# A change to a kernel

A Trainium2 kernel in Tile. Each change is traced through the code before it is run; then its result is given, and at the end why.

## The inputs

From the reference program:

~~~python
kernel_name = 'mk_adaln_ffn_d2_seqx_r8_82e8f0'
~~~

The reference program's inputs, by name, type and shape:

~~~text
x: float32 [8, 128, 512]
itok_B_0_7: int32 [8]
itok_B_3_7: int32 [8]
L0_cond_W: float32 [512, 512]
L0_cond_Wr: float32 [8, 512]
L0_cond_A: float32 [8, 16, 512]
L0_cond_B: float32 [8, 512, 16]
L0_ffn_qweight_gu: uint32 [64, 2752]
L0_ffn_qzeros_gu: uint32 [4, 344]
L0_ffn_scales_gu: float32 [4, 2752]
L0_ffn_g_idx_gu: int32 [512]
L0_ffn_qweight_down: uint32 [172, 512]
L0_ffn_qzeros_down: uint32 [10, 64]
L0_ffn_scales_down: float32 [10, 512]
L0_ffn_g_idx_down: int32 [1376]
L1_cond_weight: float32 [8, 512, 512]
L1_ffn_ln_w: float32 [512]
L1_ffn_gate_w: float32 [1792, 512]
L1_ffn_up_w: float32 [1792, 512]
L1_ffn_down_w: float32 [512, 1792]
~~~

## The kernel

This version passes the check below. Parts that the changes do not touch are left out, as marked.

~~~python
from contextlib import ExitStack
import numpy as np
import concourse.bacc as bacc
import concourse.bass as bass
import concourse.tile as tile
from concourse import mybir
from concourse._compat import with_exitstack
from concourse.bass_utils import run_bass_kernel_spmd
from concourse.engine_type import EngineType
from concourse.masks import make_identity
F32 = mybir.dt.float32
F32R = mybir.dt.float32r
I32 = mybir.dt.int32
U32 = mybir.dt.uint32
U16 = mybir.dt.uint16
BF16 = mybir.dt.bfloat16
AF = mybir.ActivationFunctionType
ALU = mybir.AluOpType
P = 128
B, T, D = 8, 128, 512
NT = B * T
TB = 512
NTB = NT // TB
NWARM = 13
KC = D // P
E, R = 8, 16
LANG_BIAS = 5.0
SCALING = 2.0
RMS_EPS = 1e-5
INTER0 = 1376
NW = INTER0 // 8
NJ0 = 11
CH0 = [P] * 10 + [INTER0 - 10 * P]
NG_GU = 4
NG_D = 10
BLOCKS0 = [(0, 4), (4, 8), (8, 11)]
INTER1 = 1792
NJ1 = INTER1 // P
BLOCKS1 = [(0, 4), (4, 8), (8, 11), (11, 14)]
EPS = 2.0**-12
HSCALE = 1.0 - 2.0**-13
FAR = 2.0**12
LEAST, MOST = 2.0**-60, 2.0**60
NGOOD = KC + NJ0 + 3 * (2 * NJ0 + KC)
def network(tc: tile.TileContext, a, out, by_groups, flag=None):
    with ExitStack() as ctx:
        network_in(ctx, tc, a, out, by_groups, flag)
def network_in(ctx, tc, a, out, by_groups, flag):
    nc = tc.nc
    const = ctx.enter_context(tc.tile_pool(name="const", bufs=1, side="left"))
    psum = ctx.enter_context(tc.tile_pool(name="psum", bufs=4, space=bass.MemoryType.PSUM))
    def pair(name):
        return psum.tile([P, 2, 512], F32, tag="ps", name=name)
    def bank(name):
        return pair(name)[:, 0, :]
    def banks_of(name, n):
        some = [pair(name) for _ in range(n // 2)]
        return [x[:, i, :] for x in some for i in range(2)]
    xT = const.tile([P, KC, NT], F32, name="xT")
    a3 = [const.tile([P, KC, NT], F32R, name=f"a{i}") for i in range(2)]
    cond_stack, h_stack, w1_stack, ad_stack = (ExitStack() for _ in range(4))
    cp = cond_stack.enter_context(tc.tile_pool(name="cond", bufs=1, side="right"))
    def split(x, hld, scaled=False, low_on=None):
        hi, lo, di = hld
        nc.scalar.activation(hi, x, AF.Copy, scale=HSCALE)
        low = x if scaled else lo
        (low_on or nc.vector).tensor_tensor(low, x, hi.bitcast(F32), ALU.subtract)
        if scaled:
            nc.scalar.activation(lo, x, AF.Copy, scale=1.0 / EPS)
        else:
            low = lo.bitcast(F32)
        nc.vector.scalar_tensor_tensor(di, low, -1.0 / EPS, hi.bitcast(F32), ALU.mult, ALU.add)
    def products(banks, pairs):
        b0, b1 = banks
        n = len(pairs)
        for i, (w, r) in enumerate(pairs):
            nc.tensor.matmul(b1, lhsT=w[2], rhs=r[2], start=(i == 0), stop=(i == n - 1))
        for h in range(2):
            for i, (w, r) in enumerate(pairs):
                nc.tensor.matmul(
                    b0, lhsT=w[h], rhs=r[h], start=(h == 0 and i == 0), stop=(h == 1 and i == n - 1)
                )
    def behind(inst, other):
        info = mybir.DependencyInfo(mybir.DependencyClass.NoSync, mybir.DependencyReason.SCHED_ONLY)
        tc.add_manual_dep(inst.ins, other.ins.name, info, reason="order")
    def joined(out, banks, tmp, add=None):
        nc.scalar.activation(tmp, banks[1], AF.Copy, scale=-EPS)
        if add is not None:
            nc.gpsimd.tensor_tensor(tmp, tmp, add, ALU.add)
        nc.vector.scalar_tensor_tensor(out, banks[0], 1.0 + EPS, tmp, ALU.mult, ALU.add)
    xsrc = a["xT"].rearrange("(c p) t -> p c t", p=P)
    wa = cp.tile([P, KC, E + E * R], F32, name="wa")
    wT = cp.tile([P, KC, D], F32, name="wT")
    bT = cp.tile([P, D], F32, name="bT")
    g_idx = const.tile([P, KC + NJ0], I32, name="g_idx")
    ids = const.tile([P, 2, B], I32, name="ids")
    shifts = const.tile([P, 2], U16, name="shifts")
    def load_x(c, tb):
        cols = slice(tb * TB, (tb + 1) * TB)
        (nc.sync, nc.scalar)[c % 2].dma_start(out=xT[:, c, cols], in_=xsrc[:, c, cols])
    nc.sync.dma_start(out=wa, in_=a["WA"])
    for c in (1, 0, 3, 2):
        load_x(c, 0)
    for half, eng in enumerate((nc.sync, nc.scalar)):
        cs = slice(2 * half, 2 * half + 2)
        eng.dma_start(out=wT[:, cs, :], in_=a["WT"][:, cs, :])
# ... lines 107 to 114 left out
    ones = cp.tile([P, TB], BF16, name="ones")
    nc.vector.memset(ones, 1.0)
    idle = bank("idle")
    for _ in range(NWARM):
        nc.tensor.matmul(idle, lhsT=ones[:, :P], rhs=ones, start=True, stop=True)
    iota_p = const.tile([P, 1], I32, name="iota_p")
    nc.gpsimd.iota(iota_p, pattern=[[0, 1]], base=0, channel_multiplier=1)
    iota_e = const.tile([P, E], I32, name="iota_e")
    nc.gpsimd.iota(iota_e, pattern=[[1, E]], base=0, channel_multiplier=0)
    ident = const.tile([P, P], F32, name="ident")
    make_identity(nc, ident)
    eps = const.tile([P, 1], F32, name="eps")
    nc.gpsimd.memset(eps, RMS_EPS)
    ln_w = const.tile([P, KC], F32, name="ln_w")
    def in_range(dst, src, n, name):
        wrap = const.tile(list(src.shape), F32, name=f"wrap_{name}")
        nc.vector.tensor_scalar(wrap, src, 0.0, float(n), ALU.is_lt, ALU.mult)
        nc.vector.tensor_tensor(wrap, wrap, src, ALU.add)
        nc.vector.tensor_scalar(dst, wrap, 0.0, float(n - 1), ALU.max, ALU.min)
    idx = const.tile([P, KC + NJ0], I32, name="idx")
    row1 = const.tile([P, B], I32, name="row1")
    def indices():
        in_range(idx[:, :KC], g_idx[:, :KC], NG_GU, "gu")
        in_range(idx[:, KC:], g_idx[:, KC:], NG_D, "d")
        lora = const.tile([P, B], F32, name="lora")
        in_range(lora, ids[:, 1, :], E, "l1")
        nc.vector.scalar_tensor_tensor(
            row1, lora, float(P), iota_p.to_broadcast([P, B]), ALU.mult, ALU.add
        )
    def gather(dst, table, at):
        return nc.gpsimd.indirect_dma_start(
            out=dst,
            out_offset=None,
            in_=table,
            in_offset=bass.IndirectOffsetOnAxis(ap=at, axis=0),
        )
# ... lines 151 to 153 left out
        for i, ps in enumerate(banks_of("experts", TB // T // 2)):
# ... lines 155 to 167 left out
    def gated(tb, banks):
        nb = TB // T
        ct = lambda shape, name, dt=F32: cp.tile(shape, dt, tag=name, bufs=2, name=name)
# ... lines 171 to 173 left out
        for i, ps in enumerate(banks):
# ... lines 175 to 197 left out
        for i, ps in enumerate(banks):
# ... lines 199 to 206 left out
    def base_of(tb):
        got = banks_of("base", KC)
        for m in range(KC):
            for c in range(KC):
                nc.tensor.matmul(
                    got[m],
                    lhsT=wT[:, c, m * P : (m + 1) * P],
                    rhs=xT[:, c, tb * TB : (tb + 1) * TB],
                    start=(c == 0),
                    stop=False,
                )
        return got
    def low_rank(base, hg):
        pg = bank("hgT")
        for i in range(TB // T):
            nc.tensor.transpose(pg[:, i * T : (i + 1) * T], hg[:, i, :], ident)
        hgT = cp.tile([P, TB], F32, tag="hgT", bufs=2, name="hgT_sb")
        nc.scalar.copy(hgT, pg)
        for m in range(KC):
            nc.tensor.matmul(
                base[m], lhsT=bT[:, m * P : (m + 1) * P], rhs=hgT, start=False, stop=True
            )
    def nibble(dst, src, s):
        nc.vector.tensor_scalar(dst, src, 4 * s, 15, ALU.logical_shift_right, ALU.bitwise_and)
    def own_nibble(dst, src, k):
        nc.vector.tensor_scalar(
            dst, src, shifts[: dst.shape[0], k // 10 : k // 10 + 1], 15,
            ALU.logical_shift_right, ALU.bitwise_and,
        )
    def zeros_gu(zq, qz, s, j0, j1):
        w = CH0[j0] // 8
        dst = zq.rearrange("p a j (s i) -> p a j s i", s=8)[:, :, :, s, :]
        src = qz[:, s // 4, :, 16 * j0 : 16 * j0 + (j1 - j0) * w]
        nibble(dst, src.rearrange("p a (j i) -> p a j i", i=w), s % 4)
    def zeros_d(zq, qz, r):
        nibble(zq[:, :, r * P : (r + 1) * P], qz, r)
    def differences(dst, wq, zq):
        nc.vector.scalar_tensor_tensor(dst, wq, 1.0, zq, ALU.subtract, ALU.subtract)
    def quantised(dst, wq, zq, n):
        differences(
            dst.rearrange("p c (h n) -> p (c h) n", n=n), wq.rearrange("p c (h n) -> p (c h) n", n=n), zq
        )
    def by_groups_of_scales():
        gu_stack = ExitStack()
        gup = gu_stack.enter_context(tc.tile_pool(name="gup", bufs=1, side="left"))
        sc = const.tile([P, 2 * NJ0, NG_GU], F32, name="sc")
        scd = const.tile([P, KC, NG_D], F32, name="scd")
        qz = gup.tile([P, 2, 2 * KC, NW], U16, name="qz")
        qws, qwds, wqs, dqs, zqs, wds, h2 = {}, {}, {}, {}, {}, {}, {}
        queues = {"act": [], "dve": []}
        load = {"act": 0.0, "dve": 0.0}
        clock = [0.0]
        def load_qw(j0, j1):
            n0, n1 = 2 * P * j0, 2 * P * j0 + 2 * sum(CH0[j0:j1])
            t = gup.tile([P, KC, 4 * P], U16, tag="qw", bufs=2, name="qw")
            nc.sync.dma_start(out=t[:, :, : n1 - n0], in_=a["qw_gu"][:, :, n0:n1])
            for j in range(j0, j1):
                at = 2 * P * (j - j0)
                qws[j] = t[:, :, at : at + 2 * CH0[j]]
        pairs0 = [(j, min(j + 2, NJ0)) for j in range(0, NJ0, 2)]
        load_qw(*pairs0[0])
        nc.sync.dma_start(
            out=qz.rearrange("p h a w -> p (h a w)"), in_=a["qzb_gu"].partition_broadcast(P)
        )
        load_qw(*pairs0[1])
        nc.sync.dma_start(out=sc, in_=a["sc_gu_T"])
        nc.sync.dma_start(out=scd, in_=a["sc_d_T"])
        nc.sync.dma_start(out=ln_w, in_=a["ln_w"])
        qzd = gup.tile([P, NJ0, P], U16, name="qzd")
        nc.sync.dma_start(
            out=qzd.rearrange("p k n -> p (k n)"), in_=a["qzb_d"].partition_broadcast(P)
        )
        def charge(engine, us):
            load[engine] = max(load[engine], clock[0] - 0.3) + us
        def queue(engine, name, us, fn, first=False, at=0.0):
            q = queues[engine]
            q.insert(0 if first else len(q), (name, us, at, fn))
        def run(engine, i):
            name, us, _, fn = queues[engine].pop(i)
            charge(engine, us)
            fn()
        def pump(slack=0.4):
            for engine, q in queues.items():
                while load[engine] < clock[0] + slack:
                    now = max(load[engine], clock[0])
                    ready = [i for i, task in enumerate(q) if task[2] <= now]
                    if not ready:
                        break
                    run(engine, ready[0])
        def flush(name):
            for engine in ("act", "dve", "act", "dve"):
                while any(task[0] == name for task in queues[engine]):
                    run(engine, 0)
        def queue_zeros(j0, j1, name):
            w = CH0[j0]
            zq = gup.tile([P, 2 * KC, j1 - j0, w], U16, tag="zq", bufs=2, name="zq")
            for j in range(j0, j1):
                zqs[j] = zq[:, :, j - j0, :]
            for s in range(8):
                queue("dve", name, 0.1 + 0.06 * (j1 - j0), lambda s=s: zeros_gu(zq, qz, s, j0, j1))
        def queue_weights(j, name):
            n = CH0[j]
            wq = gup.tile([P, KC, 2 * n], U16, tag="wq", bufs=2, name="wq")
            dq = gup.tile([P, KC, 2 * n], F32R, tag="dq", bufs=4, name="dq")
# ... lines 311 to 319 left out
        def load_down(k0, k1):
            qwds[k0] = gup.tile([P, k1 - k0, D], U16, tag="qwd", bufs=2, name="qwd")
            nc.sync.dma_start(out=qwds[k0], in_=a["qw_d"][:, k0:k1, :])
        def queue_down(k0, k1, name):
            nk = k1 - k0
            wq = gup.tile([P, nk, D], U16, tag="wqd", bufs=1, name="wqd")
            zq = gup.tile([P, nk, D], U16, tag="zqd", bufs=1, name="zqd")
# ... lines 327 to 334 left out
            for k in range(k0, k1):
                wds[k] = hp.tile([P, D], F32R, tag="wd", bufs=4, name="wd")
# ... lines 337 to 341 left out
        ratio = const.tile([P, 2 * NJ0, NG_GU - 1], F32, name="ratio")
        ratio_d = const.tile([P, KC, NG_D - 1], F32, name="ratio_d")
        def ratios():
            for r, s in ((ratio, sc), (ratio_d, scd)):
                nc.vector.tensor_tensor(r, s[:, :, 1:], s[:, :, 1:], ALU.mult)
                nc.vector.tensor_scalar(r, r, LEAST**2, None, ALU.is_lt)
                nc.vector.tensor_tensor(r, r, s[:, :, 1:], ALU.add)
                nc.vector.reciprocal(r, r)
                nc.vector.tensor_tensor(r, r, s[:, :, :-1], ALU.mult)
        def rescale(ps, by):
            wide = ps.free_size() > 512
            cost = {"act": 1.12 if wide else 0.66, "dve": 1.2 if wide else 0.69}
            engine = min(cost, key=lambda e: max(load[e], clock[0]) + cost[e])
            charge(engine, cost[engine])
            if engine == "act":
                nc.scalar.activation(ps, ps, AF.Copy, scale=by)
            else:
                nc.vector.tensor_scalar(ps, ps, by, None, ALU.mult)
        def spent(n):
            clock[0] += 0.232 * n
        def gu_products(ps, j, half, c, tb):
            for i in range(2):
                nc.tensor.matmul(
                    ps,
                    lhsT=dqs[j][:, c, half, :],
                    rhs=a3[i][:, c, tb * TB : (tb + 1) * TB],
                    start=(c == 0 and i == 0),
                    stop=(i == 1),
                    skip_group_check=(c > 0),
                )
            spent(2)
        def gu_final(ps, j, half, sl, h, width):
            n = CH0[j]
            s = sc[:n, 2 * j + half, NG_GU - 1 :]
            if half == 0:
                charge("act", 0.1 + 0.001 * width)
                last_silu[0] = nc.scalar.activation(sl, ps, AF.Silu, scale=s)
            else:
                charge("dve", 0.15 + 0.00105 * width)
                nc.vector.scalar_tensor_tensor(h, ps, s, sl, ALU.mult, ALU.mult)
        def queue_split(j, h, hi, lo, width):
            us = 0.1 + 0.001 * width
            def low():
                nc.vector.tensor_tensor(lo, h, hi.bitcast(F32), ALU.subtract)
            def high():
                nc.scalar.activation(hi, h, AF.Copy, scale=HSCALE)
                queue("dve", f"h{j}", us, low, first=True, at=load["act"] + 0.3)
            queue("act", f"h{j}", us, high, first=True, at=clock[0] + 0.6)
        def h_tiles(j):
            n = CH0[j]
            sl = gup.tile([P, 2, TB], F32, tag="sl", bufs=2, name="sl")[:n]
            h = gup.tile([P, 2, TB], F32, tag="h", bufs=2, name="h")[:n]
            h2[j] = [hp.tile([P, 2, TB], F32R, tag=f"h{i}", bufs=4, name=f"h{i}")[:n] for i in range(2)]
            return sl, h
        def gate_up_pair(j0, j1):
            sums = {(j, half): pair(("gate", "up")[half])[: CH0[j]] for j in (j0, j1) for half in range(2)}
            tiles = {j: h_tiles(j) for j in (j0, j1)}
            for c in range(KC):
                for (j, half), ps in sums.items():
                    for tb in range(NTB):
                        gu_products(ps[:, tb], j, half, c, tb)
                    if c < KC - 1:
                        rescale(ps, ratio[: CH0[j], 2 * j + half, c : c + 1])
                    else:
                        sl, h = tiles[j]
                        gu_final(ps, j, half, sl, h, 1024)
                        if half == 1:
                            queue_split(j, h, *h2[j], 1024)
                    pump()
        def gate_up_one(j):
            sums = [pair(name)[: CH0[j]] for name in ("gate", "up")]
            sl, h = h_tiles(j)
            for c in range(KC):
                for tb in range(NTB):
                    for half, ps in enumerate(sums):
                        gu_products(ps[:, tb], j, half, c, tb)
                        if c < KC - 1:
                            rescale(ps[:, tb], ratio[: CH0[j], 2 * j + half, c : c + 1])
                        else:
                            gu_final(ps[:, tb], j, half, sl[:, tb], h[:, tb], TB)
                            if half == 1:
                                queue_split(j, h[:, tb], *(x[:, tb] for x in h2[j]), TB)
                        pump()
        def down(k0, k1):
            sums = [pair("down") for _ in range(KC)]
            last = k1 == NJ0
            for k in range(k0, k1):
                n = CH0[k]
                ends = k == k1 - 1
                group = min(k, NG_D - 1)
                def one(m, tb):
                    for i in range(2):
                        nc.tensor.matmul(
                            sums[m][:, tb],
                            lhsT=wds[k][:n, m * P : (m + 1) * P],
                            rhs=h2[k][i][:, tb],
                            start=(k == k0 and i == 0),
                            stop=(i == 1),
                            skip_group_check=(k > k0),
                        )
                    spent(2)
                def final(x, m, ps):
                    charge("dve", 0.15 + 0.00105 * ps.free_size())
                    nc.vector.scalar_tensor_tensor(x, ps, scd[:, m, group : group + 1], x, ALU.mult, ALU.add)
                if last and ends:
                    for tb in range(NTB):
                        for m in range(KC):
                            one(m, tb)
                            final(xT[:, m, tb * TB : (tb + 1) * TB], m, sums[m][:, tb])
                            pump()
                    continue
                for m in range(KC):
                    for tb in range(NTB):
                        one(m, tb)
                    if ends:
                        final(xT[:, m, :].rearrange("p (b t) -> p b t", b=2), m, sums[m])
                    elif min(k + 1, NG_D - 1) > group:
                        rescale(sums[m], ratio_d[:, m, k : k + 1])
                    pump()
        def split_condition(tb, base):
            cols = slice(tb * TB, (tb + 1) * TB)
            for m in range(KC):
                hi, lo = (x[:, m, cols] for x in a3)
                nc.scalar.activation(hi, base[m], AF.Copy, scale=HSCALE)
                nc.vector.tensor_tensor(lo, base[m], hi.bitcast(F32), ALU.subtract)
        def verdict():
            want = const.tile([P, KC + NJ0], I32, name="want")
# ... lines 469 to 471 left out
            good = const.tile([P, NGOOD], F32, name="good")
# ... lines 473 to 475 left out
            for name, op in (("least", ALU.min), ("most", ALU.max)):
                t = ends[name] = const.tile([P, ns], F32, name=name)
# ... lines 478 to 483 left out
            count = const.tile([P, 2], F32, name="count")
# ... lines 485 to 487 left out
        with tc.manual_schedule(engines={EngineType.PE, EngineType.DVE, EngineType.Activation}):
# ... lines 489 to 509 left out
            hp = h_stack.enter_context(tc.tile_pool(name="h0", bufs=1, side="right"))
# ... lines 511 to 543 left out
    def in_float32():
        gp_stack = ExitStack()
        work = pools["work"] = ctx.enter_context(tc.tile_pool(name="work", bufs=3, side="left"))
        gp = gp_stack.enter_context(tc.tile_pool(name="gp", bufs=1, side="left"))
        ax = gp.tile([P, KC, NT], F32, name="ax")
        for tb in range(NTB):
# ... lines 550 to 556 left out
        h0 = h_stack.enter_context(tc.tile_pool(name="h0", bufs=1, side="right")).tile([P, NJ0, NT], F32, name="h0")
        sg = gp.tile([P, KC, 2 * INTER0], F32, name="sg")
        qz = gp.tile([P, 2, 2 * KC, NW], U16, name="qz")
# ... lines 560 to 564 left out
        for j in range(NJ0):
            n = CH0[j]
            cols = slice(2 * P * j, 2 * P * j + 2 * n)
            qw, wq = (gp.tile([P, KC, 2 * n], U16, tag=x, bufs=2, name=x) for x in ("qw", "wq"))
            zq = gp.tile([P, 2 * KC, 1, n], U16, tag="zq", bufs=2, name="zq")
            w = gp.tile([P, KC, 2 * n], F32, tag="w", bufs=2, name="w")
# ... lines 571 to 576 left out
            for tb in range(NTB):
# ... lines 578 to 588 left out
                t = work.tile([P, TB], F32, tag="t0", bufs=2, name="t0")[:n]
# ... lines 590 to 592 left out
        with tc.tile_pool(name="gd", bufs=1, side="left") as gd:
            wd = gd.tile([P, NJ0, D], F32, name="wd")
            qzd = gd.tile([P, NJ0, P], U16, name="qzd")
            qwd = gd.tile([P, NJ0, D], U16, name="qwd")
            nc.sync.dma_start(out=qwd, in_=a["qw_d"])
            for k in range(NJ0):
# ... lines 599 to 602 left out
                wq, zq = (gd.tile([P, 1, D], U16, tag=x, bufs=2, name=x) for x in ("wq", "zq"))
                dq = gd.tile([P, D], F32, tag="dq", bufs=2, name="dq")
# ... lines 605 to 625 left out
        open_l1()
    w3, w1s, wgus, pools = {}, {}, {}, {}
    last_silu = [None]
    def load_w1(b):
        w1s[b] = pools["w1"].tile([P, KC * D], F32, tag="w1", bufs=3, name="w1")
        gather(w1s[b], a["w1"], row1[:, b : b + 1])
    def load_wgu(j):
        wgus[j] = pools["l1"].tile([P, KC, 2 * P], F32, tag="wgu", bufs=2, name="wgu")
        nc.sync.dma_start(out=wgus[j], in_=a["wgu1"][j])
    def prepare(j):
        raw = wgus.pop(j)
        w3[j] = []
        for half in range(2):
            t = [pools["l1"].tile([P, KC, P], F32R, tag=f"w{i}", bufs=4, name=f"w{i}") for i in range(3)]
            split(raw[:, :, half * P : (half + 1) * P], t, low_on=nc.gpsimd)
            w3[j].append(t)
        if j + 2 < NJ1:
            load_wgu(j + 2)
    def first_w1():
        pools["w1"] = w1_stack.enter_context(tc.tile_pool(name="w1", bufs=1, side="right"))
        for b in range(3):
            load_w1(b)
    def open_l1():
        if "work" not in pools:
            pools["work"] = ctx.enter_context(tc.tile_pool(name="work", bufs=3, side="left"))
        pools["l1"] = ctx.enter_context(tc.tile_pool(name="l1", bufs=1, side="left"))
        pools["ad"] = ad_stack.enter_context(tc.tile_pool(name="ad", bufs=1, side="left"))
        a3.append(pools["l1"].tile([P, KC, NT], F32R, name="a2"))
        for j in range(2):
            load_wgu(j)
    if by_groups:
        by_groups_of_scales()
    else:
        in_float32()
    h_stack.close()
    root = const.tile([P, 1], F32, name="root")
    behind(nc.scalar.activation(root, eps, AF.Sqrt), last_silu[0])
    prepare(0)
    prepare(1)
    work, ad = pools["work"], pools["ad"]
    def one_of_two(j, tb, n, half):
        cols = slice(tb * TB, (tb + 1) * TB)
        name = ("gate", "up")[half]
        sums = pair(name)[:n]
        banks = [sums[:, i, :] for i in range(2)]
        w = w3[j][half]
        products(banks, [([x[:, c] for x in w], [x[:, c, cols] for x in a3]) for c in range(KC)])
        t = work.tile([P, TB], F32, tag=f"t{half}", bufs=2, name=f"t{half}")[:n]
        joined(t, banks, t)
        if half == 0:
            last_silu[0] = nc.scalar.activation(t, t, AF.Silu)
        return t
    def gate_up(j, tb, n, out, between=None):
        gate = one_of_two(j, tb, n, 0)
        if between is not None:
            between()
        up = one_of_two(j, tb, n, 1)
        out = up if out is None else out
        nc.vector.tensor_tensor(out, gate, up, ALU.mult)
        return out
    last_root = [None]
    def adapt(b):
        ps = bank("adapt")
        wt = w1s.pop(b)
        for c in range(KC):
            nc.tensor.matmul(
                ps,
                lhsT=xT[:, c, b * T : (b + 1) * T],
                rhs=wt[:, c * D : (c + 1) * D],
                start=(c == 0),
                stop=(c == KC - 1),
            )
        sq = work.tile([P, D], F32, tag="t0", bufs=2, name="sq")
        ss = ad.tile([P, 1], F32, tag="ss", bufs=3, name="ss")
        nc.scalar.activation(sq, ps, AF.Square, accum_out=ss)
        last_root[0] = nc.scalar.activation(ss, ss, AF.Sqrt, bias=eps, scale=1.0 / D)
        nc.vector.reciprocal(ss, ss)
        nx = work.tile([P, D], F32, tag="t1", bufs=2, name="nx")
        nc.vector.tensor_scalar(nx, ps, ss, None, ALU.mult)
        return nx
    def normed(b, nx):
        pt = bank("nxT")
        for c in range(KC):
            nc.tensor.transpose(pt[:, c * T : (c + 1) * T], nx[:, c * P : (c + 1) * P], ident)
        raw = ad.tile([P, KC, T], F32, tag="raw", bufs=2, name="raw")
        nc.vector.tensor_tensor(
            raw,
            pt.rearrange("p (c t) -> p c t", c=KC),
            ln_w[:, :, None].to_broadcast([P, KC, T]),
            ALU.mult,
        )
        split(raw, [x[:, :, b * T : (b + 1) * T] for x in a3], scaled=True)
    prev = None
    for b in range(B):
        nx = adapt(b)
        if b + 3 < B:
            load_w1(b + 3)
        if prev is not None:
            normed(b - 1, prev)
        prev = nx
    behind(nc.scalar.activation(root, root, AF.Silu), last_root[0])
    h00 = gate_up(0, 0, P, None, between=lambda: normed(B - 1, prev))
    ad_stack.close()
    w1_stack.close()
    f1 = ctx.enter_context(tc.tile_pool(name="f1", bufs=1, side="right"))
    fh = ctx.enter_context(tc.tile_pool(name="fh", bufs=1, side="left"))
    d3, h3 = {}, {}
    def prepare_down(j):
        raw = f1.tile([P, D], F32, tag="wd", bufs=2, name="wd1")
        nc.sync.dma_start(out=raw, in_=a["wd1"][:, j, :])
        d3[j] = [f1.tile([P, D], F32R, tag=f"d{i}", bufs=4, name=f"d{i}") for i in range(3)]
        split(raw, d3[j], scaled=True, low_on=nc.gpsimd)
    def gate_up3(j, tb):
        h = h00 if (j, tb) == (0, 0) else gate_up(j, tb, P, None)
        h3[j, tb] = [fh.tile([P, TB], F32R, tag=f"h{i}", bufs=9, name=f"h{i}") for i in range(3)]
        split(h, h3[j, tb])
    def down(tb, j0, j1, last, hold):
        cols = slice(tb * TB, (tb + 1) * TB)
        b1 = banks_of("down1d", KC)
        b0 = banks_of("down1", KC)
        parts = [range(j0, j1 - 1), range(j1 - 1, j1)] if hold else [range(j0, j1)]
        def passes(ps, m, js, which):
            for i, (n, j) in enumerate((n, j) for n in which for j in js):
                nc.tensor.matmul(
                    ps[m],
                    lhsT=d3[j][n][:, m * P : (m + 1) * P],
                    rhs=h3[j, tb][n],
                    start=(i == 0 and js[0] == j0),
                    stop=(i == len(which) * len(js) - 1 and js[-1] == j1 - 1),
                )
        for js in parts:
            for m in range(KC):
                passes(b1, m, js, (2,))
            for m in range(KC):
                passes(b0, m, js, (0, 1))
        for m in range(KC):
            tmp = f1.tile([P, TB], F32, tag="dt", bufs=4, name="dt")
            joined(xT[:, m, cols], (b0[m], b1[m]), tmp, add=xT[:, m, cols])
            if last:
                eng = (nc.scalar, nc.sync)[m % 2]
                eng.dma_start(out=out[m * P : (m + 1) * P, cols], in_=xT[:, m, cols])
    for j0, j1 in BLOCKS1:
        order = [(j, tb) for j in range(j0, j1) for tb in range(NTB)]
        if j0 == 0:
            order[1], order[2] = order[2], order[1]
        for j, tb in order:
            if tb == 0:
                prepare_down(j)
            gate_up3(j, tb)
            if tb == 1 and j + 1 < j1 and j + 2 < NJ1:
                prepare(j + 2)
        for tb in range(NTB):
            down(tb, j0, j1, j1 == NJ1, hold=(tb == 0))
            if tb == 0 and j1 + 1 < NJ1:
                prepare(j1 + 1)
@with_exitstack
def adaln_ffn_kernel(ctx: ExitStack, tc: tile.TileContext, a, out):
    nc = tc.nc
    outer = ctx.enter_context(tc.tile_pool(name="outer", bufs=1, side="left"))
    flag = outer.tile([P, 1], I32, name="flag")
    network(tc, a, out, True, flag)
    again = nc.values_load(flag[:1, :], min_val=0, max_val=1)
    with tc.If(again > 0, preferred_fallthrough_block=False, name="again"):
        network(tc, a, out, False)
def hidden_order(w, axis):
    return by_nibbles(w, axis, [16] * KC)
def by_nibbles(w, axis, words):
    w = np.moveaxis(np.asarray(w), axis, 0)
    parts, at = [], 0
    for n in words:
        part = w[at : at + 8 * n]
        parts.append(part.reshape(n, 8, *w.shape[1:]).swapaxes(0, 1).reshape(part.shape))
        at += 8 * n
    return np.moveaxis(np.concatenate(parts), 0, axis)
def x_order(w, axis):
    w = np.moveaxis(np.asarray(w), axis, 0)
    rest = w.shape[1:]
    w = np.moveaxis(w.reshape(64, 2, 4, *rest), (2, 1), (0, 1)).reshape(D, *rest)
    return np.moveaxis(w, 0, axis)
def x_order_undone(w):
    return np.moveaxis(w.reshape(4, 2, 64, -1), (0, 1), (2, 1)).reshape(D, -1)
def pairs(w):
    w = np.ascontiguousarray(w).astype("<u4").view("<u2")
    return w.reshape(w.shape[0], -1, 2).transpose(0, 2, 1)
def inner_order(w, axis):
    return by_nibbles(w, axis, [n // 8 for n in CH0])
def by_partition(qw, words):
    halves = pairs(qw)
    chunks_, at = [], 0
    for n in words:
        part = np.concatenate([halves[at : at + n, s // 4] for s in range(8)])
        chunks_.append(np.pad(part, ((0, P - len(part)), (0, 0)), mode="edge"))
        at += n
    return np.stack(chunks_, axis=1)
def by_output(s):
    s = np.pad(s, ((0, 0), (0, -s.shape[1] % P)), mode="edge")
    return s.reshape(len(s), -1, P).transpose(2, 1, 0)
def gate_up_order(w):
    n = w.shape[0]
    gate, up = (inner_order(h, 1) for h in (w[:, :INTER0], w[:, INTER0:]))
    cols = []
    for j, width in enumerate(CH0):
        cols += [gate[:, P * j : P * j + width], up[:, P * j : P * j + width]]
    return np.concatenate(cols, axis=1).reshape(n, 2 * INTER0)
def chunks(w):
    return w.reshape(-1, P, w.shape[1]).transpose(1, 0, 2)
# ... lines 832 to 838 left out
    gate, up = (i[k].reshape(NJ1, P, KC, P).transpose(0, 3, 2, 1) for k in ("L1_ffn_gate_w", "L1_ffn_up_w"))
# ... lines 840 to 869 left out
def kernel(**inputs):
# ... lines 871 to 873 left out
    for name, v in laid.items():
        arrays[f"in_{name}"] = v
        aps[name] = nc.dram_tensor(
            f"in_{name}", v.shape, mybir.dt.from_np(v.dtype), kind="ExternalInput"
        ).ap()
    out = nc.dram_tensor("out_0", (D, NT), F32, kind="ExternalOutput").ap()
# ... lines 880 to 885 left out
~~~

## The check

Each version is built for the chip and then run in the instruction-level simulator with its race detector on. The run must end, and the outputs must be finite and agree with the reference within bounds. A version can fail by a data race, a semaphore race, a deadlock, NaN or inf, wrong values, a read of memory that it has not written, or a refusal by the build. The simulator fills memory that was never written with NaN and refuses most reads of bytes that still belong to an earlier tile. Tile gives a tile its slot at its first write; tiles of one tag take their slots in the order in which the code first writes them, while other ready work may be reordered; a deadlock over slots is found when the kernel is built.

## Change 1, to the kernel above

~~~diff
--- before.py
+++ after.py
@@ -39,6 +39,7 @@
 BLOCKS1 = [(0, 4), (4, 8), (8, 11), (11, 14)]
 EPS = 2.0**-12
 HSCALE = 1.0 - 2.0**-13
+DSCALE = -EPS / (1.0 + EPS)
 FAR = 2.0**12
 LEAST, MOST = 2.0**-60, 2.0**60
 NGOOD = KC + NJ0 + 3 * (2 * NJ0 + KC)
@@ -60,34 +61,60 @@
     a3 = [const.tile([P, KC, NT], F32R, name=f"a{i}") for i in range(2)]
     cond_stack, h_stack, w1_stack, ad_stack = (ExitStack() for _ in range(4))
     cp = cond_stack.enter_context(tc.tile_pool(name="cond", bufs=1, side="right"))
-    def split(x, hld, scaled=False, low_on=None):
-        hi, lo, di = hld
-        nc.scalar.activation(hi, x, AF.Copy, scale=HSCALE)
-        low = x if scaled else lo
-        (low_on or nc.vector).tensor_tensor(low, x, hi.bitcast(F32), ALU.subtract)
-        if scaled:
-            nc.scalar.activation(lo, x, AF.Copy, scale=1.0 / EPS)
-        else:
-            low = lo.bitcast(F32)
-        nc.vector.scalar_tensor_tensor(di, low, -1.0 / EPS, hi.bitcast(F32), ALU.mult, ALU.add)
-    def products(banks, pairs):
-        b0, b1 = banks
-        n = len(pairs)
-        for i, (w, r) in enumerate(pairs):
-            nc.tensor.matmul(b1, lhsT=w[2], rhs=r[2], start=(i == 0), stop=(i == n - 1))
-        for h in range(2):
-            for i, (w, r) in enumerate(pairs):
-                nc.tensor.matmul(
-                    b0, lhsT=w[h], rhs=r[h], start=(h == 0 and i == 0), stop=(h == 1 and i == n - 1)
-                )
     def behind(inst, other):
         info = mybir.DependencyInfo(mybir.DependencyClass.NoSync, mybir.DependencyReason.SCHED_ONLY)
         tc.add_manual_dep(inst.ins, other.ins.name, info, reason="order")
-    def joined(out, banks, tmp, add=None):
-        nc.scalar.activation(tmp, banks[1], AF.Copy, scale=-EPS)
-        if add is not None:
-            nc.gpsimd.tensor_tensor(tmp, tmp, add, ALU.add)
-        nc.vector.scalar_tensor_tensor(out, banks[0], 1.0 + EPS, tmp, ALU.mult, ALU.add)
+    queues = {"act": [], "dve": []}
+    load = {"act": 0.0, "dve": 0.0}
+    clock = [0.0]
+    def charge(engine, us):
+        load[engine] = max(load[engine], clock[0] - 0.3) + us
+    def took(engine, n):
+        return 0.1 + n / 1000 if engine == "act" else 0.15 + n / 950
+    def queue(engine, name, us, fn, first=False, at=0.0):
+        q = queues[engine]
+        q.insert(0 if first else len(q), (name, us, at, fn))
+    def run(engine, i):
+        name, us, _, fn = queues[engine].pop(i)
+        charge(engine, us)
+        fn()
+    def pump(slack=0.4):
+        for engine, q in queues.items():
+            while load[engine] < clock[0] + slack:
+                now = max(load[engine], clock[0])
+                ready = [i for i, task in enumerate(q) if task[2] <= now]
+                if not ready:
+                    break
+                run(engine, ready[0])
+    def flush(name):
+        for engine in ("act", "dve", "act", "dve"):
+            while any(task[0] == name for task in queues[engine]):
+                run(engine, 0)
+    def spent(n):
+        clock[0] += 0.2326 * n
+    def rescale(ps, by):
+        n = ps.free_size()
+        engine = min(load, key=lambda e: max(load[e], clock[0]) + took(e, n))
+        charge(engine, took(engine, n))
+        if engine == "act":
+            nc.scalar.activation(ps, ps, AF.Copy, scale=by)
+        else:
+            nc.vector.tensor_scalar(ps, ps, by, None, ALU.mult)
+    def queue_split(name, x, parts):
+        n = x.free_size()
+        hi, lo = parts[:2]
+        def low():
+            nc.vector.tensor_tensor(lo, x, hi.bitcast(F32), ALU.subtract)
+            if len(parts) == 3:
+                queue("dve", name, took("dve", n), diff, first=True)
+        def diff():
+            nc.vector.scalar_tensor_tensor(
+                parts[2], lo.bitcast(F32), -1.0 / EPS, hi.bitcast(F32), ALU.mult, ALU.add
+            )
+        def high():
+            nc.scalar.activation(hi, x, AF.Copy, scale=HSCALE)
+            queue("dve", name, took("dve", n), low, first=True, at=load["act"] + 0.3)
+        queue("act", name, took("act", n), high, first=True, at=clock[0] + 0.6)
     xsrc = a["xT"].rearrange("(c p) t -> p c t", p=P)
     wa = cp.tile([P, KC, E + E * R], F32, name="wa")
     wT = cp.tile([P, KC, D], F32, name="wT")
@@ -253,9 +280,6 @@
         scd = const.tile([P, KC, NG_D], F32, name="scd")
         qz = gup.tile([P, 2, 2 * KC, NW], U16, name="qz")
         qws, qwds, wqs, dqs, zqs, wds, h2 = {}, {}, {}, {}, {}, {}, {}
-        queues = {"act": [], "dve": []}
-        load = {"act": 0.0, "dve": 0.0}
-        clock = [0.0]
         def load_qw(j0, j1):
             n0, n1 = 2 * P * j0, 2 * P * j0 + 2 * sum(CH0[j0:j1])
             t = gup.tile([P, KC, 4 * P], U16, tag="qw", bufs=2, name="qw")
@@ -276,27 +300,6 @@
         nc.sync.dma_start(
             out=qzd.rearrange("p k n -> p (k n)"), in_=a["qzb_d"].partition_broadcast(P)
         )
-        def charge(engine, us):
-            load[engine] = max(load[engine], clock[0] - 0.3) + us
-        def queue(engine, name, us, fn, first=False, at=0.0):
-            q = queues[engine]
-            q.insert(0 if first else len(q), (name, us, at, fn))
-        def run(engine, i):
-            name, us, _, fn = queues[engine].pop(i)
-            charge(engine, us)
-            fn()
-        def pump(slack=0.4):
-            for engine, q in queues.items():
-                while load[engine] < clock[0] + slack:
-                    now = max(load[engine], clock[0])
-                    ready = [i for i, task in enumerate(q) if task[2] <= now]
-                    if not ready:
-                        break
-                    run(engine, ready[0])
-        def flush(name):
-            for engine in ("act", "dve", "act", "dve"):
-                while any(task[0] == name for task in queues[engine]):
-                    run(engine, 0)
         def queue_zeros(j0, j1, name):
             w = CH0[j0]
             zq = gup.tile([P, 2 * KC, j1 - j0, w], U16, tag="zq", bufs=2, name="zq")
@@ -348,17 +351,6 @@
                 nc.vector.tensor_tensor(r, r, s[:, :, 1:], ALU.add)
                 nc.vector.reciprocal(r, r)
                 nc.vector.tensor_tensor(r, r, s[:, :, :-1], ALU.mult)
-        def rescale(ps, by):
-            wide = ps.free_size() > 512
-            cost = {"act": 1.12 if wide else 0.66, "dve": 1.2 if wide else 0.69}
-            engine = min(cost, key=lambda e: max(load[e], clock[0]) + cost[e])
-            charge(engine, cost[engine])
-            if engine == "act":
-                nc.scalar.activation(ps, ps, AF.Copy, scale=by)
-            else:
-                nc.vector.tensor_scalar(ps, ps, by, None, ALU.mult)
-        def spent(n):
-            clock[0] += 0.232 * n
         def gu_products(ps, j, half, c, tb):
             for i in range(2):
                 nc.tensor.matmul(
@@ -374,19 +366,11 @@
             n = CH0[j]
             s = sc[:n, 2 * j + half, NG_GU - 1 :]
             if half == 0:
-                charge("act", 0.1 + 0.001 * width)
+                charge("act", took("act", width))
                 last_silu[0] = nc.scalar.activation(sl, ps, AF.Silu, scale=s)
             else:
-                charge("dve", 0.15 + 0.00105 * width)
+                charge("dve", took("dve", width))
                 nc.vector.scalar_tensor_tensor(h, ps, s, sl, ALU.mult, ALU.mult)
-        def queue_split(j, h, hi, lo, width):
-            us = 0.1 + 0.001 * width
-            def low():
-                nc.vector.tensor_tensor(lo, h, hi.bitcast(F32), ALU.subtract)
-            def high():
-                nc.scalar.activation(hi, h, AF.Copy, scale=HSCALE)
-                queue("dve", f"h{j}", us, low, first=True, at=load["act"] + 0.3)
-            queue("act", f"h{j}", us, high, first=True, at=clock[0] + 0.6)
         def h_tiles(j):
             n = CH0[j]
             sl = gup.tile([P, 2, TB], F32, tag="sl", bufs=2, name="sl")[:n]
@@ -406,7 +390,7 @@
                         sl, h = tiles[j]
                         gu_final(ps, j, half, sl, h, 1024)
                         if half == 1:
-                            queue_split(j, h, *h2[j], 1024)
+                            queue_split(f"h{j}", h, h2[j])
                     pump()
         def gate_up_one(j):
             sums = [pair(name)[: CH0[j]] for name in ("gate", "up")]
@@ -420,7 +404,7 @@
                         else:
                             gu_final(ps[:, tb], j, half, sl[:, tb], h[:, tb], TB)
                             if half == 1:
-                                queue_split(j, h[:, tb], *(x[:, tb] for x in h2[j]), TB)
+                                queue_split(f"h{j}", h[:, tb], [x[:, tb] for x in h2[j]])
                         pump()
         def down(k0, k1):
             sums = [pair("down") for _ in range(KC)]
@@ -441,7 +425,7 @@
                         )
                     spent(2)
                 def final(x, m, ps):
-                    charge("dve", 0.15 + 0.00105 * ps.free_size())
+                    charge("dve", took("dve", ps.free_size()))
                     nc.vector.scalar_tensor_tensor(x, ps, scd[:, m, group : group + 1], x, ALU.mult, ALU.add)
                 if last and ends:
                     for tb in range(NTB):
@@ -632,15 +616,36 @@
     def load_wgu(j):
         wgus[j] = pools["l1"].tile([P, KC, 2 * P], F32, tag="wgu", bufs=2, name="wgu")
         nc.sync.dma_start(out=wgus[j], in_=a["wgu1"][j])
-    def prepare(j):
-        raw = wgus.pop(j)
-        w3[j] = []
-        for half in range(2):
-            t = [pools["l1"].tile([P, KC, P], F32R, tag=f"w{i}", bufs=4, name=f"w{i}") for i in range(3)]
-            split(raw[:, :, half * P : (half + 1) * P], t, low_on=nc.gpsimd)
-            w3[j].append(t)
-        if j + 2 < NJ1:
-            load_wgu(j + 2)
+    def weights(parts, raw, name=None):
+        hi, lo, di = parts
+        n = raw.free_size()
+        at = max(load.values())
+        tasks = [
+            ("act", lambda: nc.scalar.activation(hi, raw, AF.Copy, scale=HSCALE), 0.0),
+            ("act", lambda: nc.scalar.activation(raw, raw, AF.Copy, scale=1.0 / EPS), 0.0),
+            (
+                "dve",
+                lambda: nc.vector.scalar_tensor_tensor(
+                    lo, hi.bitcast(F32), -1.0 / EPS, raw, ALU.mult, ALU.add
+                ),
+                at + 2.5 * took("act", n),
+            ),
+            (
+                "dve",
+                lambda: nc.vector.tensor_tensor(di, hi.bitcast(F32), lo.bitcast(F32), ALU.subtract),
+                at + 2.5 * took("act", n),
+            ),
+        ]
+        for engine, fn, when in tasks:
+            if name is None:
+                fn()
+            else:
+                queue(engine, name, took(engine, n), fn, at=when)
+    def prepare(j, name=None):
+        w3[j] = [
+            pools["l1"].tile([P, KC, 2 * P], F32R, tag=f"w{i}", bufs=2, name=f"w{i}") for i in range(3)
+        ]
+        weights(w3[j], wgus.pop(j), name)
     def first_w1():
         pools["w1"] = w1_stack.enter_context(tc.tile_pool(name="w1", bufs=1, side="right"))
         for b in range(3):
@@ -660,29 +665,10 @@
     h_stack.close()
     root = const.tile([P, 1], F32, name="root")
     behind(nc.scalar.activation(root, eps, AF.Sqrt), last_silu[0])
-    prepare(0)
-    prepare(1)
-    work, ad = pools["work"], pools["ad"]
-    def one_of_two(j, tb, n, half):
-        cols = slice(tb * TB, (tb + 1) * TB)
-        name = ("gate", "up")[half]
-        sums = pair(name)[:n]
-        banks = [sums[:, i, :] for i in range(2)]
-        w = w3[j][half]
-        products(banks, [([x[:, c] for x in w], [x[:, c, cols] for x in a3]) for c in range(KC)])
-        t = work.tile([P, TB], F32, tag=f"t{half}", bufs=2, name=f"t{half}")[:n]
-        joined(t, banks, t)
-        if half == 0:
-            last_silu[0] = nc.scalar.activation(t, t, AF.Silu)
-        return t
-    def gate_up(j, tb, n, out, between=None):
-        gate = one_of_two(j, tb, n, 0)
-        if between is not None:
-            between()
-        up = one_of_two(j, tb, n, 1)
-        out = up if out is None else out
-        nc.vector.tensor_tensor(out, gate, up, ALU.mult)
-        return out
+    for j in range(2):
+        prepare(j)
+        load_wgu(j + 2)
+    l1, work, ad = pools["l1"], pools["work"], pools["ad"]
     last_root = [None]
     def adapt(b):
         ps = bank("adapt")
@@ -714,7 +700,12 @@
             ln_w[:, :, None].to_broadcast([P, KC, T]),
             ALU.mult,
         )
-        split(raw, [x[:, :, b * T : (b + 1) * T] for x in a3], scaled=True)
+        hi, lo, di = (x[:, :, b * T : (b + 1) * T] for x in a3)
+        nc.scalar.activation(hi, raw, AF.Copy, scale=HSCALE)
+        nc.vector.tensor_tensor(lo, raw, hi.bitcast(F32), ALU.subtract)
+        nc.vector.scalar_tensor_tensor(
+            di, lo.bitcast(F32), -1.0 / EPS, hi.bitcast(F32), ALU.mult, ALU.add
+        )
     prev = None
     for b in range(B):
         nx = adapt(b)
@@ -724,60 +715,119 @@
             normed(b - 1, prev)
         prev = nx
     behind(nc.scalar.activation(root, root, AF.Silu), last_root[0])
-    h00 = gate_up(0, 0, P, None, between=lambda: normed(B - 1, prev))
-    ad_stack.close()
     w1_stack.close()
     f1 = ctx.enter_context(tc.tile_pool(name="f1", bufs=1, side="right"))
-    fh = ctx.enter_context(tc.tile_pool(name="fh", bufs=1, side="left"))
+    load["act"] = load["dve"] = clock[0]
     d3, h3 = {}, {}
-    def prepare_down(j):
-        raw = f1.tile([P, D], F32, tag="wd", bufs=2, name="wd1")
-        nc.sync.dma_start(out=raw, in_=a["wd1"][:, j, :])
-        d3[j] = [f1.tile([P, D], F32R, tag=f"d{i}", bufs=4, name=f"d{i}") for i in range(3)]
-        split(raw, d3[j], scaled=True, low_on=nc.gpsimd)
-    def gate_up3(j, tb):
-        h = h00 if (j, tb) == (0, 0) else gate_up(j, tb, P, None)
-        h3[j, tb] = [fh.tile([P, TB], F32R, tag=f"h{i}", bufs=9, name=f"h{i}") for i in range(3)]
-        split(h, h3[j, tb])
-    def down(tb, j0, j1, last, hold):
-        cols = slice(tb * TB, (tb + 1) * TB)
-        b1 = banks_of("down1d", KC)
-        b0 = banks_of("down1", KC)
-        parts = [range(j0, j1 - 1), range(j1 - 1, j1)] if hold else [range(j0, j1)]
-        def passes(ps, m, js, which):
-            for i, (n, j) in enumerate((n, j) for n in which for j in js):
+    def gu_sums(ps, j, half, tb, which):
+        for i in which:
+            for c in range(KC):
                 nc.tensor.matmul(
-                    ps[m],
-                    lhsT=d3[j][n][:, m * P : (m + 1) * P],
-                    rhs=h3[j, tb][n],
-                    start=(i == 0 and js[0] == j0),
-                    stop=(i == len(which) * len(js) - 1 and js[-1] == j1 - 1),
+                    ps,
+                    lhsT=w3[j][i][:, c, half * P : (half + 1) * P],
+                    rhs=a3[i][:, c, tb * TB : (tb + 1) * TB],
+                    start=(i == 2 and c == 0),
+                    stop=(c == KC - 1 and i != 0),
+                    skip_group_check=(i != 2),
                 )
-        for js in parts:
+        spent(KC * len(which))
+    def gu_done(ps, half, sl, h):
+        n = ps.free_size()
+        if half == 0:
+            charge("act", took("act", n))
+            nc.scalar.activation(sl, ps, AF.Silu, scale=1.0 + EPS)
+        else:
+            charge("dve", took("dve", n))
+            nc.vector.scalar_tensor_tensor(h, ps, 1.0 + EPS, sl, ALU.mult, ALU.mult)
+    def gate_up(j, together=True, between=None):
+        sums = [pair(name) for name in ("gate", "up")]
+        sl = f1.tile([P, 2, TB], F32, name="sl")
+        h = f1.tile([P, 2, TB], F32, name="h")
+        h3[j] = [f1.tile([P, 2, TB], F32R, tag=f"h{i}", bufs=4, name=f"h{i}") for i in range(3)]
+        for tbs in [slice(0, 2)] if together else [slice(0, 1), slice(1, 2)]:
+            for which in ((2,), (0, 1)):
+                for half in range(2):
+                    for tb in range(tbs.start, tbs.stop):
+                        gu_sums(sums[half][:, tb], j, half, tb, which)
+                    if which == (2,):
+                        rescale(sums[half][:, tbs], DSCALE)
+                    else:
+                        gu_done(sums[half][:, tbs], half, sl[:, tbs], h[:, tbs])
+                    pump()
+            if between is not None:
+                between()
+                between = None
+        queue_split(f"h{j}", h, h3[j])
+    def load_down(j0, j1):
+        raws = {}
+        for k0 in range(j0, j1, 2):
+            k1 = min(k0 + 2, j1)
+            raws[k0, k1] = f1.tile([P, 2, D], F32, tag="wd", bufs=2, name="wd1")[:, : k1 - k0]
+            nc.sync.dma_start(out=raws[k0, k1], in_=a["wd1"][:, k0:k1, :])
+        return raws
+    def prepare_down(raws):
+        for (k0, k1), raw in raws.items():
+            t = [f1.tile([P, 2, D], F32R, tag=f"d{i}", bufs=2, name=f"d{i}")[:, : k1 - k0] for i in range(3)]
+            for k in range(k0, k1):
+                d3[k] = [x[:, k - k0] for x in t]
+            weights(t, raw, "down")
+    def down(j0, j1):
+        sums = [pair("down") for _ in range(KC)]
+        last = j1 == NJ1
+        def one(m, tb, j, which):
+            for i in which:
+                nc.tensor.matmul(
+                    sums[m][:, tb],
+                    lhsT=d3[j][i][:, m * P : (m + 1) * P],
+                    rhs=h3[j][i][:, tb],
+                    start=(i == 2 and j == j0),
+                    stop=(j == j1 - 1 and i != 0),
+                    skip_group_check=(i != 2),
+                )
+            spent(len(which))
+        def done(m, x, ps):
+            charge("dve", took("dve", ps.free_size()))
+            nc.vector.scalar_tensor_tensor(x, ps, 1.0 + EPS, x, ALU.mult, ALU.add)
+        for js in (range(j0, j1 - 1), range(j1 - 1, j1)):
             for m in range(KC):
-                passes(b1, m, js, (2,))
+                for j in js:
+                    for tb in range(NTB):
+                        one(m, tb, j, (2,))
+                if j1 - 1 in js:
+                    rescale(sums[m], DSCALE)
+                pump()
+        halves = [slice(0, 1), slice(1, 2)] if last else [slice(0, 2)]
+        for tbs in halves:
             for m in range(KC):
-                passes(b0, m, js, (0, 1))
-        for m in range(KC):
-            tmp = f1.tile([P, TB], F32, tag="dt", bufs=4, name="dt")
-            joined(xT[:, m, cols], (b0[m], b1[m]), tmp, add=xT[:, m, cols])
-            if last:
-                eng = (nc.scalar, nc.sync)[m % 2]
-                eng.dma_start(out=out[m * P : (m + 1) * P, cols], in_=xT[:, m, cols])
-    for j0, j1 in BLOCKS1:
-        order = [(j, tb) for j in range(j0, j1) for tb in range(NTB)]
-        if j0 == 0:
-            order[1], order[2] = order[2], order[1]
-        for j, tb in order:
-            if tb == 0:
-                prepare_down(j)
-            gate_up3(j, tb)
-            if tb == 1 and j + 1 < j1 and j + 2 < NJ1:
-                prepare(j + 2)
-        for tb in range(NTB):
-            down(tb, j0, j1, j1 == NJ1, hold=(tb == 0))
-            if tb == 0 and j1 + 1 < NJ1:
-                prepare(j1 + 1)
+                for tb in range(tbs.start, tbs.stop):
+                    for j in range(j0, j1):
+                        one(m, tb, j, (0, 1))
+                x = xT[:, m, :].rearrange("p (b t) -> p b t", b=NTB)[:, tbs]
+                done(m, x, sums[m][:, tbs])
+                if last:
+                    cols = slice(tbs.start * TB, tbs.stop * TB)
+                    eng = (nc.scalar, nc.sync)[m % 2]
+                    eng.dma_start(out=out[m * P : (m + 1) * P, cols], in_=xT[:, m, cols])
+                pump()
+    with tc.manual_schedule(engines={EngineType.PE, EngineType.DVE, EngineType.Activation}):
+        for j0, j1 in BLOCKS1:
+            for j in range(j0, j1):
+                if j > 0 and j + 1 < NJ1:
+                    prepare(j + 1, f"w{j + 1}")
+                    if j + 3 < NJ1:
+                        load_wgu(j + 3)
+                if j == j0:
+                    prepare_down(load_down(j0, j1))
+                flush(f"w{j}")
+                if j == 0:
+                    gate_up(0, together=False, between=lambda: normed(B - 1, prev))
+                    ad_stack.close()
+                else:
+                    gate_up(j)
+            flush("down")
+            for j in range(j0, j1):
+                flush(f"h{j}")
+            down(j0, j1)
 @with_exitstack
 def adaln_ffn_kernel(ctx: ExitStack, tc: tile.TileContext, a, out):
     nc = tc.nc
~~~

### Trace

1. The hunks in order.
 - `DSCALE` is added.
 - `split`, `products` and `joined` go. The scheduler helpers (`queues`, `load`, `clock`, `charge`, `pump`, `flush`, `rescale`, `queue_split`) move to network scope, with costs from `took`.
 - In `by_groups_of_scales` the old helpers are removed and the calls adapted.
 - `prepare` now uses `w{i}` tiles [P, KC, 256] with bufs=2, and `weights` splits them, optionally deferred through the queues.
 - `normed` splits by hand with an unscaled `lo`.
 - Layer 1 is rewritten: `gu_sums`, `gu_done`, `gate_up`, `load_down`, `prepare_down` and `down`, all under `manual_schedule`. Pool `f1` has tags sl, h, h0..h2, wd and d0..d2; `fh` goes; `ad_stack` closes later.

2. Arithmetic. `weights` makes raw/EPS, lo = (raw-hi)/EPS and di = hi-lo. The activations have lo = x-hi and di = hi-lo/EPS. The PSUM sum is DSCALE·b1 + b0, finally times 1+EPS, which is -EPS·b1 + (1+EPS)·b0. The 1/EPS terms of wl·xl cancel as long as exactly one side is scaled. Before, the gate/up side scaled `normed`; now it scales the weights. The down side still scales d3 only. The values are right.

3. PSUM flags. `start=(i == 2 and c == 0)` opens each bank once, and each tb is its own 2 KiB bank. After the DVE/ACT rescale, the matmuls with i in (0,1) carry start False. The Trainium skill's PSUM page says engine writes leave the has_written bits alone, so these matmuls add onto the rescaled data. `down` does the same with j == j0. It takes 4 pairs, which is all 8 banks, after the gate/up pairs are finished. `gate_up(0)` holds 2 pairs plus nxT, 3 of 4. This closes.

4. Space. f1 is sl 4096 + h 4096 + h0..2 3·4·4096 = 49152 + wd 8192 + d 3·2·4096 = 24576, in all 90112 bytes. The old f1 plus fh was 36864 + 55296 = 92160. `ad` now overlaps f1, adding about 4.2 KB. The net growth is about 2 KB. Left side: const about 52 KB, work 8192, l1 49152. The total is near 204000 against about 208 KiB. Some const tiles are only partly printed, but they are small.

5. Pool order. `ad` is the last pool on the left and nothing opens above it before `ad_stack.close()`. `w1_stack` closes before f1 opens on the right. In `load_wgu(j + 3)`, tile j+3 needs the slot of tile j+1, whose readers are traced later. The DMA on SP only has to wait, and those readers do not depend on it. This closes.

6. Deferred tasks. `weights` puts hi and raw/EPS on "act" with at = 0.0, and lo and di on "dve" with `at + 2.5 * took("act", n)`. Besides act coming first in the loop, nothing but that time estimate makes `pump` trace the act functions before the dve ones. Can a dve task be traced while its act tasks still sit in the queue? With n = 1024, took(act) = 1.124 and took(dve) = 1.228; with n = 512, .612 and .689. Take the clock as 0 at `load["act"] = load["dve"] = clock[0]`.

7. j = 0. `prepare_down` queues A1..A4 (act) and D1..D4 (dve, at 2.81). Then `gate_up(0, together=False)`:
 - clock .930: rescale on act, load 1.242 < 1.330, A1 runs, act 2.366.
 - 1.861: rescale on dve, 2.25; D1 is not ready.
 - 3.722: silu, act 4.034 < 4.122, A2 runs, act 5.158. D1 runs, after A1 and A2; dve 4.65.
 - 5.582: dve 5.97, A3 runs (act 6.407), D2 runs (dve 7.20).
 - 6.513: rescale on act, 7.019; neither engine runs a task.
 - 7.443: rescale on act, 7.755 < 7.843, A4 runs, act 8.879. D3 runs in the same pump, after act; dve 8.43.
 - 9.304: silu, act 9.616; D4 runs, dve 10.23.
 - 11.165: dve max(10.23, 10.865) + .689 = 11.554.
 All pairs are in order here, D1 and D3 only because act comes first in the loop. `queue_split` then puts h0's `high` on act with at 11.765.

8. j = 1. `prepare(2, "w2")` computes at = max(9.616, 11.554) + 2.81 = 14.364. The act queue is [h0 high, w2 hi, w2 raw/EPS]; the dve queue is [w2 lo, w2 di]. `flush("w1")` finds nothing, since `prepare(1)` ran undeferred. `gate_up(1)` works on both tb:
 - half 0, (2,): `spent` twice 4, clock 13.026. `rescale` compares act 14.15 with dve 14.25 and takes act: load max(9.616, 12.726) + 1.124 = 13.850. The pump bound is 13.426, so act runs nothing. For dve, now = 13.026 < 14.364, so nothing.
 - half 1, (2,): clock 14.886. `rescale` compares 16.01 with 16.11 and takes act again: load max(13.850, 14.586) + 1.124 = 15.710. The pump bound is 15.286 and `while load[engine] < clock[0] + slack` is false for act, so nothing runs. For dve, load 11.554 < 15.286, now = 14.886 and 14.364 <= 14.886, so w2's lo task is ready and runs.

9. What does that task read? It is `scalar_tensor_tensor(lo, hi.bitcast(F32), -1.0 / EPS, raw, ...)`. `hi` is w3[2][0], a tile made in `prepare(2)`. Its only writer is the activation still in the act queue, so in program order the tile has no write before this read and no dependency can be drawn to one. The tile has not even received a slot; under tag w0 the bytes belong to earlier tiles 0 and 1. `raw` is also still unscaled. The second dve task, di, reads the same `hi`; with dve load max(11.554, 14.586) + 1.228 = 15.814 it waits for a later pump. The absolute clock base cancels out of these comparisons, and so does any history before the reset of `load`, provided no tasks are left over from the first layer. The deciding margins (.42 for act, .52 for dve) are far beyond rounding.

10. Could a later `flush` repair it? `flush("w2")` runs at j = 2, after this pump, and the lo task is already popped. There is no such path.

11. Remaining places. h and sl have one slot each. h0's `low` must be traced before `gu_done` of j = 1 writes h at clock 22.3, and pumps at 18.6 precede that. d and wd hold two tiles per block and turn over after `down`. `normed(B - 1)` precedes tb 1 of `gate_up(0)`. The left-out lines might still call `split` or `products`; that is not shown and is not guessed at.

12. Weighing. Arithmetic, PSUM flags, pools and space hold. The certain fault, fixed at trace time on every schedule, is the DVE read of w3[2][0] ahead of its ScalarE write in `gate_up(1)`. The forecast is a read of a tile that was never written. Wrong values would follow only if that read were let through.

Verdict before the run: it reads memory that it has not written, or goes out of bounds (chance of passing: 6 in 100).

### Result

The version deadlocked.

~~~text
DeadlockException: Deadlock detected!
Tile wgu_1626 (needed by I-1627, InstDMACopy from kernel.py::618) is waiting for a slot of tag 'wgu' (without tag= or offset=, a tile's tag is its name) of pool 'l1' (bufs=2); all of that tag's slots are held by wgu_1327, wgu_1336.
Tile wd1_2362 (needed by I-2363, InstDMACopy from kernel.py::766) is waiting for a slot of tag 'wd' of pool 'f1' (bufs=2); all of that tag's slots are held by wd1_1952, wd1_1954.
Tile h_1631 (needed by I-1688, InstTensorScalarPtr from kernel.py::741) is waiting for a slot of tag 'h' (without tag= or offset=, a tile's tag is its name) of pool 'f1' (bufs=1); all of that tag's slots are held by h_1544.
If the tiles on a line above must be live at the same time, raise bufs= for their tag or give some of them another tag.
  line 930, in kernel: with tile.TileContext(nc) as tc:
~~~

## Trying a fix

The message's `h_1631`, written by the `gu_done` of j = 1, wants the single slot held by `h_1544`, j = 0's. h0's `high` must run after 11.765, but act load stays past every pump bound: 13.850 against 13.426, 15.710 against 15.286, 19.432 against 19.008. So `high` and `low`, the readers of `h_1544`, are traced only after the DVE write at 22.330, and manual order cannot move `low`, which is on DVE too, ahead. The untagged `h` with one slot set this off; the `wgu` and `wd` lines are likely consequences. With one slot and the manual order kept, a repair must trace those readers before the write; a second slot would leave this to estimates. Step 9's early `lo` is the same slip: a time estimate instead of an order. The ACT task has to queue its DVE successors.

~~~diff
--- before.py
+++ after.py
@@ -620,26 +620,24 @@
         hi, lo, di = parts
         n = raw.free_size()
-        at = max(load.values())
-        tasks = [
-            ("act", lambda: nc.scalar.activation(hi, raw, AF.Copy, scale=HSCALE), 0.0),
-            ("act", lambda: nc.scalar.activation(raw, raw, AF.Copy, scale=1.0 / EPS), 0.0),
-            (
-                "dve",
-                lambda: nc.vector.scalar_tensor_tensor(
-                    lo, hi.bitcast(F32), -1.0 / EPS, raw, ALU.mult, ALU.add
-                ),
-                at + 2.5 * took("act", n),
-            ),
-            (
-                "dve",
-                lambda: nc.vector.tensor_tensor(di, hi.bitcast(F32), lo.bitcast(F32), ALU.subtract),
-                at + 2.5 * took("act", n),
-            ),
-        ]
-        for engine, fn, when in tasks:
+        def later(engine, fn, at=0.0):
             if name is None:
                 fn()
             else:
-                queue(engine, name, took(engine, n), fn, at=when)
+                queue(engine, name, took(engine, n), fn, at=at)
+        def high():
+            nc.scalar.activation(hi, raw, AF.Copy, scale=HSCALE)
+        def low():
+            nc.vector.scalar_tensor_tensor(
+                lo, hi.bitcast(F32), -1.0 / EPS, raw, ALU.mult, ALU.add
+            )
+        def diff():
+            nc.vector.tensor_tensor(di, hi.bitcast(F32), lo.bitcast(F32), ALU.subtract)
+        def scaled():
+            nc.scalar.activation(raw, raw, AF.Copy, scale=1.0 / EPS)
+            at = load["act"] + 0.3
+            later("dve", low, at)
+            later("dve", diff, at)
+        later("act", high)
+        later("act", scaled)
     def prepare(j, name=None):
         w3[j] = [
@@ -753,4 +751,5 @@
                         rescale(sums[half][:, tbs], DSCALE)
                     else:
+                        flush(f"h{j - 1}")
                         gu_done(sums[half][:, tbs], half, sl[:, tbs], h[:, tbs])
                     pump()
~~~

The flush traces both readers of the previous `h` before `gu_done` overwrites it. `scaled` queues `low` and `diff` only after `high` and itself are traced, so every DVE read follows its writes. Both ACT and DVE queues stay first in, first out for weights, and each flush serves ACT first. No space is added. The remaining risks are the first layer's shifted pumps behind left-out lines and a fault that the deadlock hid; the other slot turnovers recount clean. Chance of passing: 83 in 100.

The patched version passed the check.

The pass confirms the two hunks together; neither ran alone, nor on a chip. The patch cures the slot deadlock by fixing the order. The early `lo` never appeared in a message, so its hunk is not proven by itself. The flush also stands before the silu of half 0, which does not write `h`, and takes `diff`, which does not read it. That gives up some freedom of order; the rest of the change stays.

## Why change 1 failed

With one slot, a new tile's first write waits for every reader of the old one. `manual_schedule` keeps each listed engine's traced order, so a reader traced behind that write on the same engine can never release the slot. Here that reader is `low` of j = 0, which runs on DVE like the write of `h`; `high` runs on ACT and does not wait for that write. Before the change, `gate_up3` called `split` at once, so the readers of each product were traced before the next product; no queue deferred them.

On a chip. The build stops while the instructions are being ordered, so no program exists and nothing reaches a chip.

The trace in hindsight. Step 11 went wrong: "h0's `low` must be traced before `gu_done` of j = 1 writes h at clock 22.3, and pumps at 18.6 precede that". It named the right condition but assumed that a pump at 18.6 runs the task. There the silu charge had already raised the act load to max(15.710, 18.308) + 1.124, so `high` stayed queued and `low` was not even in the dve queue. Steps 7 and 8 had already worked out the loads needed.

Step 5 closed the `wgu` wait because the readers do not depend on the new load. It did not ask whether those readers could be stuck behind another act task. By the code, `flush("w2")` first pops the `high` of j = 1, which needs the blocked write of `h`, and the act tasks of w2 follow it.

The lo-before-hi order of steps 8 and 9 recounts correctly: 14.364 is ready at clock 14.886 while act is too loaded. The message does not report it, and what it would do alone was not run. Step 12 forecast it as the failure and missed the deadlock.

To carry over. When a tile has readers deferred through a load-driven queue under a kept engine order, find the first write of the tile that takes over its slot and, where that write is on the same engine as a reader or holds up that engine, check that a flush or a pump traces those readers before it. For a pump, compute the load against the bound: an earlier pump proves nothing unless it pops the reader.
